# A change to a kernel

A Trainium2 kernel in raw Bass. Each change is traced through the code before it is run; then its result is given, and at the end why.

## The inputs

From the reference program:

~~~python
kernel_name = 'mk_seq_postln_d1_jaxref_r8_6f9bcb'
~~~

The reference program's inputs, by name, type and shape:

~~~text
L0_attn_x: float32 [4, 512, 256]
L0_attn_A_log: float32 [256, 16]
L0_attn_D: float32 [256]
L0_attn_W_x: float32 [96, 256]
L0_attn_W_dt: float32 [256, 64]
L0_attn_b_dt: float32 [256]
L0_ffn_router_w: float32 [256, 8]
L0_ffn_w1: float32 [8, 256, 1024]
L0_ffn_w2: float32 [8, 512, 256]
L0_ffn_w_gate: float32 [256, 1024]
L0_ffn_w_up: float32 [256, 1024]
L0_ffn_w_down: float32 [1024, 256]
~~~

## The kernel

This version passes the check below. Parts that the changes do not touch are left out, as marked.

~~~python
from contextlib import ExitStack
import numpy as np
import concourse.bass as bass
from concourse import mybir
P = 128
NB = 4
L = 512
T = NB * L
D = 256
DT = D // P
NS = 16
GC = P // NS
NG = D // GC
NQ = NG // 4
R = 64
XR = R + 2 * NS
TT = L // P
E = 8
INTER = 512
SI = 1024
NI = SI // P
NBLK = (2 * T) // P + E - 1
REGION = T + P
NLIST = E * REGION + P
ROW = D + 2
TRASH = T
EPS = 1e-5
# ... lines 28 to 31 left out
ACT = mybir.ActivationFunctionType
ALU = mybir.AluOpType
AX = mybir.AxisListType.X
ds = bass.ds
PREP = ["dp", "z0", "z1", "B", "C"]
FIRST_QUAD = ["x0", "x1", "x2", "x3"]
RING = 3
TURN = ["turn0", "turn1"]
GATES = [f"{w}{i}" for i in range(NI) for w in "gu"]
BANK = {"down0": 0, "dp": 1, "z0": 2, "z1": 1, "down1": 0, "turn0": 2, "turn1": 1, "back0": 1, "back1": 2,
        "logits": 0, "C": 1, "x0": 0, "x1": 2, "x2": 0, "x3": 2, "g0": 2, "u0": 0, "tokens": 1, "g1": 2, "u1": 0, "g2": 1, "u2": 2, "ranks": 0,
        "g3": 1, "u3": 2, "g4": 0, "u4": 1, "g5": 2, "u5": 0, "g6": 1, "u6": 2, "g7": 0, "u7": 1}
NWORK = 7
NRAW = 4
LATE = ["down0.2", "down0.3", "down0", "down1"] + [f"down1.{k}" for k in range(4)]
TENSOR_AT = {0: ["down0.2", "dp"], 1: ["down0.3", "z0"], 2: ["z1"], 3: ["turn0", "turn1"], 4: ["down1.0"],
             5: ["down1.1"], 6: ["down1.2"], 7: ["down1.3"], 8: ["back0", "back1"], 10: ["logits"], 11: ["C", "g0"],
             12: ["tokens", "u0"], 13: ["g1"], 14: ["u1"], 16: ["ranks", "g2"], 17: ["u2"], 18: ["g3"], 19: ["u3"],
             20: ["g4"], 21: ["u4"], 22: ["g5"], 23: ["u5"], 24: ["g6"], 25: ["u6"], 26: ["g7"], 27: ["u7"],
             29: ["B", "down0.0"], 30: ["down0.1"]}
SCALAR_AT = {2: ["dp"], 3: ["z0"], 4: ["z1"], 5: ["log"], 7: ["turn0", "turn1"], 9: ["back0", "back1"], 11: ["twin"],
             12: ["logits"], 14: ["g0", "C"], 16: ["g1"], 18: ["g2"], 19: ["ex"], 20: ["g3"], 22: ["g4"], 24: ["g5"],
             26: ["g6"], 28: ["g7"]}
VECTOR_AT = {3: ["down0"], 4: ["turn0", "turn1"], 7: ["delta"], 8: ["dx"], 9: ["down1"], 10: ["back0", "back1"],
             14: ["tokens", "first"], 15: ["u0", "second"], 17: ["u1"], 18: ["ranks"], 19: ["u2", "ex"], 20: ["rows"],
             21: ["u3"], 23: ["u4"], 25: ["u5"], 27: ["u6"], 29: ["u7"]}
POOL_AT = {5: ["rstd"], 16: ["g0"], 17: ["tok"], 20: ["g2"], 21: ["scatter0"], 22: ["scatter1"], 23: ["scatter2"],
           24: ["g4"], 25: ["scatter3"], 26: ["scatter4"], 27: ["scatter5"], 28: ["g6", "scatter6"], 29: ["scatter7"]}
TENSOR_0 = {7: ["dp"], 11: ["z0", "z1"], 20: ["C"], 29: ["B"]}
SCALAR_0 = {9: ["dp"], 12: ["z0"], 13: ["z1"], 14: ["log"], 22: ["C"]}
VECTOR_0 = {16: ["delta"], 18: ["dx"]}
POOL_0 = {}
SHARED_ACT = {22: 0, 24: 1, 26: 2, 28: 3}
SHARED_DVE = {23: 0, 25: 1, 27: 2, 29: 3}
LAST_QUAD_AT = 2
Y1_AT, Y0_AT = 2, 22
RT_STEPS = 21
PREP_STEPS = PREP + ["log", "delta", "dx"]
def side_steps(tables, b, n):
    for name in tables[min(b, 1)].get(n, ()):
        m = b + (1 if name in PREP_STEPS else -2 if name in LATE else -1)
        if 0 <= m < NB:
            yield m, name
LAST, REST = NB - 1, NB - 2
AFTER = ([(REST, "down0.2"), (LAST, "quad"), (REST, "down0.3"), (LAST, "turn0"), (LAST, "turn1")]
         + [(REST, f"down1.{k}") for k in range(3)]
         + [(LAST, "back0"), (LAST, "back1"), (REST, "down1.3"), (LAST, "logits"), (LAST, "g0"), (LAST, "tokens"),
            (LAST, "u0"), (LAST, "g1"), (LAST, "u1"), (LAST, "ranks")]
         + [(LAST, n) for n in GATES[4:]]
         + [(LAST, f"down{i}.{k}") for i in range(2) for k in range(4)])
DVE_GATED = (0, 1, 2, 3, 5, 7)
def count_uses():
    held, uses = [0] * NWORK, {}
    def use(m, name, k):
        held[k] += 1
        uses[m, name] = (k, held[k])
    for name in PREP + FIRST_QUAD:
        if name in BANK:
            use(0, name, BANK[name])
    for b in range(NB):
        for n in range(NG):
            for m, name in side_steps((TENSOR_0, TENSOR_AT), b, n):
                name, _, piece = name.partition(".")
                if piece in ("", "0") and name in BANK:
                    use(m, name, BANK[name])
    k = 1
    for m, name in AFTER:
        name, _, piece = name.partition(".")
        if name != "quad" and piece in ("", "0"):
            use(m, name, k)
            k = (k + 1) % NWORK
    return uses, held
USES, HELD = count_uses()
SCAN_ACT, SETUP_ACT, SCAN_DVE, SETUP_DVE = 3, 7, 5, 9
PACK = [("wp", DT * XR), ("bcsel", 2 * P), ("bdt", DT), ("dpar", DT), ("alog", NG), ("ysel", 4 * 32),
        ("ident", P), ("rw", DT * E), ("rev", E), ("region", E), ("expert", E), ("block", NBLK)]
COL = {}
for _name, _n in PACK:
    COL[_name] = (sum(n for _, n in COL.values()) if COL else 0, _n)
NPACK = sum(n for _, n in PACK)
def program(nc, A, out):
    acc_d = nc.dram_tensor("acc_rows", [T + P, D], F32).ap()
    dd_d = nc.dram_tensor("delta_rows", [NB, 2, DT, 4, GC, 4, L], F32).ap()
    slot_d = nc.dram_tensor("slots", [NLIST, ROW], F32).ap()
    with ExitStack() as ctx:
        top = [(nc.sbuf_base + 63) // 64 * 64]
        def at(name, shape, dt=F32, offset=None):
            size = int(np.prod(shape[1:])) * (2 if dt == BF16 else 4)
            if offset is None:
                offset = top[0]
                top[0] += (size + 31) // 32 * 32
            return nc.alloc_sbuf_tensor_at(name, shape, dt, offset=offset)
        def sem(name):
            return ctx.enter_context(nc.semaphore(name))
        pk = at("pack", [P, NPACK])
        def col(name, rows=P):
            o, n = COL[name]
            return pk[0:rows, o:o + n]
# ... lines 130 to 136 left out
        rstd = at("rstd", [P, TT])
# ... lines 138 to 140 left out
        tok = at("tok", [P, NB, TT], I32)
# ... lines 142 to 152 left out
        ex = at("ex", [P, TT])
# ... lines 154 to 169 left out
        xlo = at("xlo", [P, DT, L], F32R)
        xe_offset = top[0]
        xe = at("xe", [P, 2, TT, ROW])
        wd = at("wd", [P, NI, D])
        th_offset = top[0]
        th = at("th", [P, 2, L])
        gh = at("gh", [P, 2, L])
        act_offset = top[0]
        act = at("act", [P, NI, L])
        wg_hi = at("wg_hi", [P, 2, DT, SI], F32R)
        wg_lo = at("wg_lo", [P, 2, DT, SI], F32R)
        lower_raw = at("lower_raw", [P, 2, P], F32, th_offset)
        wg_raw = at("wg_raw", [P, 2, DT, SI], F32, act_offset)
        epoch = top[0]
        KB = 1024
# ... lines 185 to 187 left out
        rel = at("rel", [P, DT, L], F32, epoch + 56 * KB)
        lnt = at("lnt", [P, DT, L], F32, epoch + 60 * KB)
# ... lines 190 to 193 left out
        xT = at("xT", [P, DT, T], F32, epoch + 88 * KB)
# ... lines 195 to 223 left out
        bank = [ctx.enter_context(nc.psum_tensor(f"bank{k}", [P, L], F32)) for k in range(8)]
# ... lines 225 to 229 left out
        x_in = sem("x_in")
# ... lines 231 to 242 left out
        z_log = sem("z_log")
        delta_ready = sem("delta_ready")
        dx_ready = sem("dx_ready")
        kept = [sem("delta_kept"), sem("dx_kept")]
        wide_in = [[sem(f"wide_{w}_in{k}") for k in range(RING)] for w in ("delta", "dx")]
        first = {n: sem(f"first_{n}") for n in ("exp", "log", "delta", "dx")}
# ... lines 249 to 262 left out
        xhi_ready = sem("xhi_ready")
        picked = sem("picked")
        ex_ready = sem("ex_ready")
        rt_step = sem("rt_step")
        ent_ready = sem("ent_ready")
        scattered = sem("scattered")
        gated_ready = [sem("gated_even_ready"), sem("gated_odd_ready")]
        sums_out = sem("sums_out")
        info_ready = sem("info_ready")
        pads_ready = sem("pads_ready")
        raw_in = [sem(f"raw_in{k}") for k in range(NRAW)]
        early_in = [sem(f"early_in{e}") for e in range(E // 2)]
        hi_split = sem("hi_split")
# ... lines 276 to 300 left out
        def xn_of(k):
            return xe[:, k, :, 0:D]
        def rel_of(m):
            return rel if m else rel_0
        def filled(eng, m, name):
            k, u = USES[m, name]
            eng.wait_ge(full[k], u)
            return shared_banks[k]
        def drain_of(eng, m, name):
            k, u = USES[m, name]
            eng.wait_ge(drained[k], u)
        def drained_by(instr, m, name):
            instr.then_inc(drained[USES[m, name][0]], 1)
        def wide_is_in(eng, what, k):
            eng.wait_ge(wide_in[what][k % RING], 16 * ((k - (NQ, 1)[what]) // RING + 1))
        def kept_with(m):
            return 16 * DT * m, 16 * (1 + DT * m)
        def alone(eng):
            eng.sem_inc(passed, 1)
        def blocks(eng, step):
            rounds = (NBLK - 5) // 4 - 1
            for c in range(4):
                step(0, c)
            for i in range(rounds):
                for c in range(4, 8):
                    step(i, c)
            for c in range(4 * rounds + 4, NBLK):
                step(0, c)
        @block.tensor
        def _(pe):
            def fill(m, name):
                k, u = USES[m, name]
                if u > 1:
                    pe.wait_ge(drained[k], u - 1)
                elif k == 6:
                    pe.wait_ge(bx_ready, NG * NB)
                elif k >= 3:
                    pe.wait_ge(scanned, NG * NB)
                return shared_banks[k]
            def filled_by(mm, m, name):
                mm.then_inc(full[USES[m, name][0]], 1)
            def prep(m, name):
                if name == "dp":
                    pe.wait_ge(x_in, 16 * (m + 1))
                    w = fill(m, name)
                    for k in range(DT):
                        mm = nc.tensor.matmul(w[0:XR, :], col("wp")[:, k * XR:(k + 1) * XR],
                                              xT[:, k, m * L:(m + 1) * L], start=(k == 0), stop=(k == DT - 1))
                elif name in ("z0", "z1"):
                    w = fill(m, name)
                    dt = int(name[1])
                    if dt == 0:
                        drain_of(pe, m, "dp")
                    mm = nc.tensor.matmul(w[:, :], col("bcsel")[0:R, dt * P:(dt + 1) * P], dps[0:R, :], start=True, stop=True)
                elif name == "B":
                    drain_of(pe, m, "dp")
                    if m > 0:
                        pe.wait_ge(bx_ready, NG * m)
                    nc.tensor.matmul(b_p[:, :], col("bcsel")[R:XR, 0:P], dps[R:XR, :], start=True,
                                     stop=True).then_inc(b_ready, 1)
                    return
                else:
                    w = fill(m, name)
                    mm = nc.tensor.matmul(w[:, :], col("bcsel")[R:XR, P:2 * P], dps[R:XR, :], start=True, stop=True)
                filled_by(mm, m, name)
            def sum_quad(b, k):
                pe.wait_ge(hc_ready, NG * b + 4 * k + 4)
                if k % 4 == 0 and b + k > 0:
                    pe.wait_ge(y_taken, DT * b + k // 4)
                for q in range(4):
                    mm = nc.tensor.matmul(yp[32 * q:32 * q + 32, :], col("ysel")[:, (k % 4) * 32:(k % 4) * 32 + 32],
                                          hc[:, (4 * k + q) % 8, :], start=(k % 4 == 0), stop=(k % 4 == 3))
                mm.then_inc(y_quads, 1)
            def post(m, name):
# ... lines 375 to 422 left out
                else:
                    name, piece = name.split(".")
                    i, piece = int(name[4]), int(piece)
                    w = shared_banks[USES[m, name][0]] if piece else fill(m, name)
                    t = piece // 2
                    for k in range(piece % 2 * NI // 2, (piece % 2 + 1) * NI // 2):
                        if i == 0 and t == 0:
                            pe.wait_ge(gated_ready[k % 2], NI // 2 * m + k // 2 + 1)
                        mm = nc.tensor.matmul(w[:, t * D:(t + 1) * D],
                                              act[:, k, (2 * i + t) * P:(2 * i + t + 1) * P], wd[:, k, :],
                                              start=(k == 0), stop=(k == NI - 1))
                    if piece == 3:
                        filled_by(mm, m, name)
            def spread(dst, n, rows):
                dt, k, q = n // 16, n // 4 % 4, n % 4
                r = slice(32 * q, 32 * q + 32)
                return nc.tensor.matmul(dst[:, :], sel[r, k, :], rows[r, dt, :], start=True, stop=True)
            def expand(n):
                if n % 16 == 0:
                    pe.wait_ge((first["delta"], delta_ready)[n // 16], 1)
                if n >= 3:
                    pe.wait_ge(scanned, n - 2)
                spread(da[n % 3], n, rel_0).then_inc(expanded, 1)
# ... lines 446 to 450 left out
            expand(0)
            pe.wait_ge(first["dx"], 1)
            for q in range(4):
                w = fill(0, f"x{q}")
# ... lines 455 to 473 left out
            def turn_rows(i):
                pe.wait_ge(rows_in[i % 4], 16 * (i // 4 + 1))
                if i >= 1:
                    pe.wait_ge(xbT_ready, i)
                for dt in range(DT):
                    mm = nc.tensor.transpose(xt_p[:, dt * P:(dt + 1) * P], xb[:, i % 4, dt * P:(dt + 1) * P], ident)
                mm.then_inc(xt_full, 1)
# ... lines 481 to 498 left out
            def turn_act(i):
                pe.wait_ge(ab_ready, i + 1)
                if i >= 1:
                    pe.wait_ge(aT_ready, i)
                for k in range(INTER // P):
                    mm = nc.tensor.transpose(at_p[:, k * P:(k + 1) * P], ab[:, i % 2, k * P:(k + 1) * P], ident)
                mm.then_inc(at_full, 1)
            def down(i):
                expert = pe.value_load(info[0:1, 0, i:i + 1], min_val=0, max_val=E - 1)
                base = pe.snap(expert * (INTER // P * D))
                pe.wait_ge(aT_ready, i + 1)
                if i >= 2:
                    pe.wait_ge(ob_ready, i - 1)
                for k in range(INTER // P):
                    mm = nc.tensor.matmul(out_p[i % 2][:, 0:D], aT[:, i % 2, k * P:(k + 1) * P],
                                          w2_flat[:, ds(base + k * D, D)], start=(k == 0), stop=(k == INTER // P - 1))
                mm.then_inc(out_full, 1)
# ... lines 516 to 536 left out
        def _(se):
            act_ = nc.scalar.activation
            def prep(m, name):
                if name == "dp":
                    w = filled(se, m, name)
                    drained_by(act_(dps[:, :], w[0:XR, :], ACT.Copy), m, name)
                elif name in ("z0", "z1"):
                    dt = int(name[1])
                    if m > 0:
                        for k in range(2):
                            if kept_with(m - 1)[k]:
                                se.wait_ge(kept[k], kept_with(m - 1)[k])
                    w = filled(se, m, name)
                    rel = rel_of(m)
                    bias = col("bdt")[:, dt:dt + 1]
                    act_(lnt[:, dt, :], w[:, :], ACT.Abs, bias=bias)
                    drained_by(act_(rel[:, dt, :], w[:, :], ACT.Relu, bias=bias), m, name)
                elif name == "log":
                    drain_of(se, m, "z1")
                    act_(lnt[:, :, :], lnt[:, :, :], ACT.Exp, scale=-1.0).then_inc(z_exp, 1)
                    se.wait_ge(z_exp, m + 1)
                    act_(lnt[:, :, :], lnt[:, :, :], ACT.Ln, bias=1.0).then_inc(z_log, 1)
                else:
                    w = filled(se, m, name)
                    if m >= 2:
                        se.wait_ge(hc_ready, NG * (m - 1))
                    drained_by(act_(cc[:, m % 2, :], w[:, :], ACT.Copy), m, name)
            def post(m, name):
                if name in ("turn0", "turn1"):
                    i = int(name[4])
                    se.wait_ge(rstd_ready, m + 1)
                    if m > 0:
                        se.wait_ge(scattered, 128 * m)
                    w = filled(se, m, name)
                    for t in range(2):
                        a = act_(xe[:, 0, 2 * i + t, 0:D], w[:, t * D:(t + 1) * D], ACT.Identity,
                                 bias=nbias[:, 2 * i + t:2 * i + t + 1], scale=rstd[:, 2 * i + t:2 * i + t + 1])
                    drained_by(a, m, name)
                elif name == "twin":
                    drain_of(se, m, "turn1")
                    if m > 0:
                        if m == LAST:
                            se.wait_ge(sums_out, 16 * NB)
                        else:
                            drain_of(se, m - 1, "down1")
                    act_(xn_of(1), xn_of(0), ACT.Copy).then_inc(twin_ready, 1)
                elif name in ("back0", "back1"):
                    dt = int(name[4])
                    w = filled(se, m, name)
                    act_(xhi[:, dt, :], w[:, :], ACT.Copy).then_inc(xhi_ready, 1)
                elif name == "logits":
                    w = filled(se, m, name)
                    drained_by(act_(lgt[:, :], w[0:2 * E, :], ACT.Copy), m, name)
                elif name == "ex":
                    se.wait_ge(picked, m + 1)
                    act_(ex[:, :], gap[:, :], ACT.Exp).then_inc(ex_ready, 1)
                else:
                    i = int(name[1:])
                    w = filled(se, m, name)
                    if i == 0:
                        se.wait_ge(sums_out, 16 * (m + 1))
                    if i >= 2:
                        se.wait_ge(gated_ready[i % 2], NI // 2 * m + i // 2)
                    act_(gh[:, i % 2, :], w[:, :], ACT.Copy, scale=0.5)
                    drained_by(act_(th[:, i % 2, :], w[:, :], ACT.Tanh, scale=0.5), m, name)
            se.wait_ge(packed, 16)
            act_(aneg[:, :], col("alog"), ACT.Exp).then_inc(const_ready, 1)
            act_(rw[:, :, 0, :], col("rw").rearrange("p (k e) -> p k e", e=E), ACT.Copy).then_inc(const_ready, 1)
            se.wait_ge(lower_in, 16)
            act_(lower[:, :, :], lower_raw[:, :, :], ACT.Copy).then_inc(const_ready, 1)
            for name in ("dp", "z0", "z1"):
                prep(0, name)
            drain_of(se, 0, "z1")
            for dt in range(DT):
                act_(lnt[:, dt, :], lnt[:, dt, :], ACT.Exp, scale=-1.0).then_inc((first["exp"], z_exp)[dt], 1)
            for dt in range(DT):
                se.wait_ge((first["exp"], z_exp)[dt], 1)
                act_(lnt[:, dt, :], lnt[:, dt, :], ACT.Ln, bias=1.0).then_inc((first["log"], z_log)[dt], 1)
            se.wait_ge(b_ready, 1)
            act_(bb[:, :], b_p[:, :], ACT.Copy).then_inc(bb_ready, 1)
            act_(ex[:, :], col("alog")[:, 0:TT], ACT.Exp)
            se.wait_ge(dconst, SCAN_DVE)
# ... lines 619 to 638 left out
            def split(j):
                e, k = divmod(j, DT)
                if e < E // 2:
                    se.wait_ge(early_in[e], 16)
                    if e < 2:
                        se.wait_ge(scanned, NG * NB)
                    else:
                        se.wait_ge(decay_ready, NG * NB)
                    raw = w1[:, E - 1 - e, 1, k, :].bitcast(F32)
                else:
                    se.wait_ge(raw_in[(j - E) % NRAW], 16 * ((j - E) // NRAW + 1))
                    filled(se, LAST, "u7" if e < 6 else "down1")
                    raw = w1_raw[:, (j - E) % NRAW, :]
                act_(w1[:, E - 1 - e, 0, k, :], raw, ACT.Copy).then_inc(hi_split, 1)
# ... lines 653 to 665 left out
            def rows(i):
                se.wait_ge(xt_full, i + 1)
                if i >= 2:
                    se.wait_ge(up_full, i - 1)
                act_(xbT[:, i % 2, 0, :, :].rearrange("p k t -> p (k t)"), xt_p[:, 0:D],
                     ACT.Copy).then_inc(xb_hi_ready, 1)
            def silu(i):
                se.wait_ge(gate_full, i + 1)
                if i >= 2:
                    se.wait_ge(ab_ready, i - 1)
                else:
                    se.wait_ge(lo_split, E + NRAW + 1)
                act_(sg[:, i % 2, :], gate_p[i % 2][:, :], ACT.Silu).then_inc(sg_ready, 1)
            def scale(i):
                se.wait_ge(out_full, i + 1)
                se.wait_ge(list_in[i % 8], 16 * (i // 8 + 1))
                if i >= 2:
                    se.wait_ge(added, 16 * (i - 1))
                if i == 0:
                    se.wait_ge(sums_out, 16 * (NB + 1))
                act_(ob[:, i % 2, :], out_p[i % 2][:, 0:D], ACT.Copy,
                     scale=lst[:, i % 8, 1:2]).then_inc(ob_ready, 1)
            rows(0)
            rows(1)
# ... lines 690 to 705 left out
                             bias=fin_nb[:, j:j + 1], scale=fin_rs[:, j:j + 1])
                a.then_inc(fin_ready, 1)
        @block.vector
        def _(ve_):
            tt = nc.vector.tensor_tensor
            chain = {"k": 0}
            def prep(m, name):
                if name == "delta":
                    ve_.wait_ge(z_log, m + 1)
                    tt(out=rel[:, :, :], in0=rel[:, :, :], in1=lnt[:, :, :], op=ALU.add).then_inc(delta_ready, 1)
                else:
                    ve_.wait_ge(delta_ready, m + 1)
                    ve_.wait_ge(x_in, 16 * (m + 1))
                    tt(out=lnt[:, :, :], in0=rel[:, :, :], in1=xT[:, :, m * L:(m + 1) * L],
                       op=ALU.mult).then_inc(dx_ready, 1)
            def drive(k):
                b = k // NQ
                ve_.wait_ge(b_ready, b + 1)
                wide_is_in(ve_, 1, k)
                at_ = wide[1][k % RING]
                wide_b = b_p[:, :].unsqueeze(1).to_broadcast([P, 4, L])
                tt(out=at_[:, :, :], in0=at_[:, :, :], in1=wide_b, op=ALU.mult).then_inc(bx_ready, 8 if k == 1 else 4)
            def drive_first(q):
                ve_.wait_ge(bb_ready, 1)
                w = filled(ve_, 0, f"x{q}")
                drained_by(tt(out=wide[1][0][:, q, :], in0=w[:, :], in1=bb[:, :], op=ALU.mult), 0, f"x{q}")
            def scan(b, n):
                ve_.wait_ge(decay_ready, NG * b + n + 1)
                if NG * b + n < 4:
                    drain_of(ve_, 0, f"x{n}")
                else:
                    ve_.wait_ge(bx_ready, NG * b + n + 1)
                if NG * b + n >= 4:
                    ve_.wait_ge(hc_ready, NG * b + n - 3)
                nc.vector.tensor_tensor_scan(out=h[:, n % 4, :], data0=da[(NG * b + n) % 3][:, :],
                                             data1=wide[1][(NG * b + n) // 4 % RING][:, n % 4, :],
                                             initial=0.0, op0=ALU.mult, op1=ALU.add).then_inc(scanned, 1)
            def take_y(b, dt):
                ve_.wait_ge(y_quads, NQ * b + 4 * dt + 4)
                nc.vector.scalar_tensor_tensor(out=rT[:, dt, :], in0=xT[:, dt, b * L:(b + 1) * L],
                                               scalar=dp1[:, dt:dt + 1], in1=yp[:, :], op0=ALU.mult,
                                               op1=ALU.add).then_inc(y_taken, 1)
            def post(m, name):
                def link(instr):
                    chain["k"] += 1
                    instr.then_inc(rt_step, 1)
                    ve_.wait_ge(rt_step, RT_STEPS * m + chain["k"])
                def per_token(ap):
                    return ap.unsqueeze(2).to_broadcast([P, TT, E])
                def per_expert(ap):
                    return ap.unsqueeze(1).to_broadcast([P, TT, E])
# ... lines 757 to 813 left out
                    link(tt(out=pr[:, :, :, :], in0=oh[:, :, :, :], in1=rank, op=ALU.mult))
                    link(nc.vector.tensor_reduce(out=posf[:, :, :], in_=pr[:, :, :, :], axis=AX, op=ALU.add))
                    assert chain["k"] == RT_STEPS, chain
                    nc.vector.tensor_copy(pos[:, m, :, :], posf[:, :, :]).then_inc(ent_ready, 1)
                elif name[0] == "u":
                    i = int(name[1:])
                    drain_of(ve_, m, f"g{i}")
                    w = filled(ve_, m, name)
                    drained_by(nc.vector.scalar_tensor_tensor(out=act[:, i, :], in0=th[:, i % 2, :], scalar=1.0,
                                                              in1=w[:, :], op0=ALU.add, op1=ALU.mult), m, name)
                    if i % 2 and m < LAST:
                        gate(m, i)
                else:
                    i = int(name[4])
                    in_place = m >= REST
                    if in_place:
                        ve_.wait_ge(scattered, 128 * (m + 1))
                    w = filled(ve_, m, name)
                    two = w[:, :].rearrange("p (t d) -> p t d", d=D)
                    sums = gh[:, i, :].rearrange("p (t d) -> p t d", d=D)
                    x4 = xe[:, 1, 2 * i:2 * i + 2, 0:D]
                    drained_by(tt(out=x4 if in_place else sums, in0=two, in1=x4, op=ALU.add), m, name)
            def gate(m, i):
                drain_of(ve_, m, f"u{i}")
                tt(out=act[:, i, :], in0=act[:, i, :], in1=gh[:, i % 2, :],
                   op=ALU.mult).then_inc(gated_ready[i % 2], 1)
            nc.vector.memset(mhalf[:, :], -0.5).then_inc(dconst, 1)
            ve_.wait_ge(packed, 16)
            nc.vector.tensor_copy(offs[:, 0, :], region).then_inc(dconst, 1)
            nc.vector.tensor_scalar_add(dp1[:, :], col("dpar"), 1.0).then_inc(dconst, 1)
            ve_.wait_ge(const_ready, 2)
            nc.vector.tensor_scalar_mul(aneg[:, :], aneg[:, :], -1.0).then_inc(dconst, 1)
            tt(out=rw[:, :, 1, :], in0=col("rw").rearrange("p (k e) -> p k e", e=E),
               in1=rw[:, :, 0, :].bitcast(F32), op=ALU.subtract).then_inc(dconst, 1)
            ve_.wait_ge(x_in, 16)
            for dt in range(DT):
                ve_.wait_ge((first["log"], z_log)[dt], 1)
                tt(out=rel_0[:, dt, :], in0=rel_0[:, dt, :], in1=lnt[:, dt, :],
                   op=ALU.add).then_inc((first["delta"], delta_ready)[dt], 1)
                ve_.wait_ge((first["delta"], delta_ready)[dt], 1)
                tt(out=lnt[:, dt, :], in0=rel_0[:, dt, :], in1=xT[:, dt, 0:L],
                   op=ALU.mult).then_inc((first["dx"], dx_ready)[dt], 1)
            ve_.wait_ge(dconst, SCAN_DVE)
            for b in range(NB):
                if b == 1:
                    ve_.wait_ge(dconst, SETUP_DVE)
                for n in range(NG):
# ... lines 861 to 863 left out
                        drive((NG * b + n) // 4)
                    scan(b, n)
                    if n == Y1_AT and b > 0:
                        take_y(b - 1, 1)
                    if n == Y0_AT:
                        take_y(b, 0)
                    for m, name in side_steps((VECTOR_0, VECTOR_AT), b, n):
                        (prep if name in PREP_STEPS else post)(m, name)
                    if b == 0 and n in SHARED_DVE:
                        side, k = divmod(SHARED_DVE[n], DT)
                        ve_.wait_ge(const_ready, SCAN_ACT + SHARED_DVE[n] + 1)
                        tt(out=wg_lo[:, side, k, :], in0=wg_raw[:, side, k, :],
                           in1=wg_hi[:, side, k, :].bitcast(F32), op=ALU.subtract).then_inc(dconst, 1)
            def split(j):
                e, k = divmod(j, DT)
                ve_.wait_ge(hi_split, j + 1)
                at_ = w1[:, E - 1 - e, :, k, :]
                raw = at_[:, 1, :].bitcast(F32) if e < E // 2 else w1_raw[:, (j - E) % NRAW, :]
                tt(out=at_[:, 1, :], in0=raw, in1=at_[:, 0, :].bitcast(F32), op=ALU.subtract).then_inc(lo_split, 1)
            split(0)
            split(1)
# ... lines 885 to 890 left out
                split(j)
            for name in ("back0", "back1"):
                post(LAST, name)
            post(REST, "down1")
            for name in ("tokens", "first", "second", "u0", "ex", "ranks", "rows"):
                post(LAST, name)
            gate(LAST, 0)
            post(LAST, "u1")
            gate(LAST, 1)
            blk = {"k": 0}
            def info_link(instr):
                blk["k"] += 1
                instr.then_inc(info_step, 1)
                ve_.wait_ge(info_step, blk["k"])
            def by_expert(ap):
                return ap.unsqueeze(1).to_broadcast([1, NBLK, E])
            def by_block(ap):
                return ap.unsqueeze(2).to_broadcast([1, NBLK, E])
# ... lines 909 to 931 left out
                                                     in1=btc[:, 5, :], op0=ALU.mult, op1=ALU.add))
            info_link(tt(out=btc[:, 7, :], in0=btc[:, 6, :], in1=btc[:, 1, :], op=ALU.mult))
            info_link(nc.vector.tensor_copy(info[:, 0, :], btc[:, 2, :]))
            nc.vector.tensor_scalar_add(info[:, 1, :], btc[:, 7, :], float(E * REGION)).then_inc(info_ready, 1)
            for i in range(2, NI):
                post(LAST, f"u{i}")
                if i in DVE_GATED:
                    gate(LAST, i)
            for j in range(4, 12):
                split(j)
            post(LAST, "down0")
            def rows_lo(i):
                ve_.wait_ge(xb_hi_ready, i + 1)
                at_ = xbT[:, i % 2, :, :, :].rearrange("p s k t -> p s (k t)")
                tt(out=at_[:, 1, :], in0=xt_p[:, 0:D], in1=at_[:, 0, :].bitcast(F32),
                   op=ALU.subtract).then_inc(xbT_ready, 1)
            def gated(i):
                ve_.wait_ge(sg_ready, i + 1)
                ve_.wait_ge(up_full, i + 1)
                if i >= 2:
                    ve_.wait_ge(at_full, i - 1)
                else:
                    ve_.wait_ge(lo_split, E + NRAW + 2)
                tt(out=ab[:, i % 2, :], in0=up_p[i % 2][:, :], in1=sg[:, i % 2, :], op=ALU.mult).then_inc(ab_ready, 1)
            def turned(i):
                ve_.wait_ge(at_full, i + 1)
                if i >= 2:
                    ve_.wait_ge(out_full, i - 1)
                nc.vector.tensor_copy(aT[:, i % 2, :], at_p[:, :]).then_inc(aT_ready, 1)
# ... lines 961 to 989 left out
        def _(po):
            def rstd_of(lo_, hi_, done, k, buffers):
# ... lines 992 to 994 left out
                alone(po)
                po.tensor_scalar(out=ve[:, r], in0=var, scalar1=EPS, scalar2=None, op0=ALU.add).then_inc(rs_step, 1)
                own = 1 if mv is fin_mv else 0
                po.wait_ge(rs_step, 2 * k + 1 + own)
                po.tensor_tensor(out=rstd[:, r], in0=ve[:, r], in1=mhalf[:, r], op=ALU.pow)
                po.tensor_scalar(out=nbias[:, r], in0=mean, scalar1=-1.0, scalar2=None,
                                 op0=ALU.mult).then_inc(rs_step, 1)
                po.wait_ge(rs_step, 2 * k + 2 + own)
                alone(po)
                po.tensor_tensor(out=nbias[:, r], in0=nbias[:, r], in1=rstd[:, r], op=ALU.mult).then_inc(done, 1)
            def post(m, name):
                if name == "rstd":
                    po.wait_ge(stats, 2 * (m + 1))
                    if m > 0:
                        drain_of(po, m - 1, "turn1")
                    rstd_of(0, TT, rstd_ready, m, (mv, ve, mhalf, rstd, nbias))
                elif name == "tok":
                    if m > 0:
                        po.wait_ge(scattered, 128 * m)
                    po.tensor_copy(xe[:, :, :, D:D + 1].squeeze(3).bitcast(I32),
                                   tok[:, m, :].unsqueeze(1).to_broadcast([P, 2, TT])).then_inc(tok_ready, 1)
                elif name[0] == "g":
                    i = int(name[1:])
                    drain_of(po, m, f"u{i}")
                    alone(po)
                    po.tensor_tensor(out=act[:, i, :], in0=act[:, i, :], in1=gh[:, i % 2, :],
                                     op=ALU.mult).then_inc(gated_ready[i % 2], 1)
                else:
                    k, t = divmod(int(name[7:]), TT)
                    if k + t == 0:
                        po.wait_ge(tok_ready, m + 1)
                    if k == 1:
                        po.wait_ge(twin_ready, m + 1)
                    po.wait_ge(ent_ready, m + 1)
                    alone(po)
                    po.indirect_dma_start(out=slot_d, in_=xe[:, k, t, :], in_offset=None,
                                          out_offset=bass.IndirectOffsetOnAxis(ap=pos[:, m, k, t:t + 1], axis=0)
                                          ).then_inc(scattered, 16)
            po.wait_ge(dconst, 2)
            for b in range(NB):
                if b == 1:
                    po.wait_ge(tok_in, 16)
                for n in range(NG):
# ... lines 1038 to 1043 left out
                    po.tensor_tensor(out=hc[:, n % 8, :], in0=h[:, n % 4, :], in1=cc[:, b % 2, :],
                                     op=ALU.mult).then_inc(hc_ready, 1)
                    for m, name in side_steps((POOL_0, POOL_AT), b, n):
                        post(m, name)
            post(LAST, "rstd")
            post(LAST, "tok")
            for j in range(2 * TT):
                post(LAST, f"scatter{j}")
            for i in range(NI):
                if i not in DVE_GATED:
                    post(LAST, f"g{i}")
            def add(i):
                po.wait_ge(ob_ready, i + 1)
                if i >= 1:
                    po.wait_ge(added, 16 * i)
                alone(po)
                po.indirect_dma_start(out=acc_d, in_=ob[:, i % 2, :], in_offset=None, compute_op=ALU.add,
                                      out_offset=bass.IndirectOffsetOnAxis(ap=lst[:, i % 8, 0:1].bitcast(I32), axis=0)
                                      ).then_inc(added, 16)
            po.wait_ge(sums_out, 16 * (NB + 1))
            for i in range(NBLK - 1):
                add(i)
# ... lines 1066 to 1071 left out
        def _(sp):
            sp.dma_start(pk[:, :], A["pack"]).then_inc(packed, 16)
            sp.dma_start(xT[:, :, 0:L], A["xT"][:, :, 0:L]).then_inc(x_in, 16)
            sp.dma_start(sel[:, :, :], A["sel"]).then_inc(sel_in, 16)
            sp.dma_start(lower_raw[:, :, :], A["lower"]).then_inc(lower_in, 16)
            sp.dma_start(tok[:, :, :], A["tok"]).then_inc(tok_in, 16)
            def rows_to(m, what, dt, done):
                sp.dma_start(dd_d[m, what, dt].rearrange("k c q l -> q (k c) l"), (rel, lnt)[what][:, dt, :]
                             ).then_inc(done, 16)
            def keep(m, what):
                sp.wait_ge((delta_ready, dx_ready)[what], m + 1)
                for dt in range(DT):
                    rows_to(m, what, dt, kept[what])
# ... lines 1085 to 1094 left out
                sp.dma_start(wide[what][k % RING][:, :, :].rearrange("p q l -> p (q l)"),
                             dd_d[b, what, c // 4, c % 4].rearrange("c q l -> c (q l)").unsqueeze(0)
                             .to_broadcast([NS, GC, 4 * L])).then_inc(wide_in[what][k % RING], 16)
            def rows_of(table, m):
                return table[m * L:(m + 1) * L, :].rearrange("(t p) d -> p t d", p=P)
            def store(m):
                src = gh[:, :, :].rearrange("p i (t d) -> p (i t) d", d=D) if m < REST else xn_of(1)
                drain_of(sp, m, "down1")
                alone(sp)
                sp.dma_start(rows_of(acc_d, m), src).then_inc(sums_out, 16)
            sp.wait_ge(first["dx"], 1)
            rows_to(0, 1, 0, first_kept)
            load_wide(1, 1)
            load_wide(2, 1)
            sp.wait_ge(dx_ready, 1)
            rows_to(0, 1, 1, kept[1])
            for b in range(1, NB):
                sp.wait_ge(x_in, 16 * b)
                sp.dma_start(xT[:, :, b * L:(b + 1) * L], A["xT"][:, :, b * L:(b + 1) * L]).then_inc(x_in, 16)
            sp.dma_start(wg_raw[:, :, :, :], A["wgu"]).then_inc(shared_in, 16)
            sp.dma_start(acc_d[T:T + P, :], A["empty"][:, 0:D]).then_inc(sums_out, 16)
            sp.dma_start(slot_d[E * REGION:NLIST, :], A["empty"]).then_inc(padded, 16)
            sp.dma_start(wd[:, :, :], A["wd"]).then_inc(down_in, 16)
            def load_early(e):
                sp.dma_start(w1[:, E - 1 - e, 1, :, :].bitcast(F32), A["w1"][:, e, :, :]).then_inc(early_in[e], 16)
            def load_piece(j):
                if j >= E + NRAW:
                    sp.wait_ge(lo_split, j - NRAW + 1)
                sp.dma_start(w1_raw[:, (j - E) % NRAW, :],
                             A["w1"][:, j // DT, j % DT, :]).then_inc(raw_in[(j - E) % NRAW], 16)
            def load_w2(lo_, hi_):
                sp.dma_start(w2[:, lo_:hi_, :, :], A["w2"][:, lo_:hi_, :, :]).then_inc(w2_in, 16)
# ... lines 1127 to 1155 left out
            def pad(e):
                row = sp.value_load(pads[0:1, e:e + 1], min_val=0, max_val=E * REGION - P)
                sp.dma_start(slot_d[ds(row, P), :], A["empty"]).then_inc(padded, 16)
# ... lines 1159 to 1161 left out
            def list_row(i):
                return sp.value_load(info[0:1, 1, i:i + 1], min_val=0, max_val=NLIST - P)
            def fetch(i):
                row = list_row(i)
                if i >= 4:
                    sp.wait_ge(xt_full, i - 3)
                if i >= 8:
                    sp.wait_ge(added, 16 * (i - 7))
                alone(sp)
                sp.dma_start(xb[:, i % 4, :], slot_d[ds(row, P), 0:D]).then_inc(rows_in[i % 4], 16)
                sp.dma_start(lst[:, i % 8, :], slot_d[ds(row, P), D:ROW]).then_inc(list_in[i % 8], 16)
# ... lines 1173 to 1194 left out
def kernel(**inputs):
# ... lines 1196 to 1199 left out
    def tiles(a):
        return np.ascontiguousarray(a.reshape(-1, P, a.shape[-1]).transpose(1, 0, 2))
# ... lines 1202 to 1222 left out
    for name, v in (("rev", E - np.arange(E)), ("region", REGION * np.arange(E)), ("expert", np.arange(E)),
                    ("block", np.arange(NBLK))):
        parts[name] = np.tile(v.astype(np.float32), (P, 1))
# ... lines 1226 to 1234 left out
        "xT": tiles(x.reshape(T, D).T),
# ... lines 1236 to 1246 left out
    args = {n: nc.dram_tensor(f"in_{n}", a.shape, mybir.dt.from_np(a.dtype), kind="ExternalInput").ap()
            for n, a in arrays.items()}
    out = nc.dram_tensor("out", (T, D), F32, kind="ExternalOutput").ap()
# ... lines 1250 to 1253 left out
~~~

## The check

Each version is built for the chip and then run in the instruction-level simulator with its race detector on. The run must end, and the outputs must be finite and agree with the reference within bounds. A version can fail by a data race, a semaphore race, a deadlock, NaN or inf, wrong values, a read of memory that it has not written, or a refusal by the build. The simulator fills memory that was never written with NaN and refuses most reads of bytes that still belong to an earlier tile.

## Change 1, to the kernel above

~~~diff
--- before.py
+++ after.py
@@ -39,28 +39,28 @@
 TURN = ["turn0", "turn1"]
 GATES = [f"{w}{i}" for i in range(NI) for w in "gu"]
 BANK = {"down0": 0, "dp": 1, "z0": 2, "z1": 1, "down1": 0, "turn0": 2, "turn1": 1, "back0": 1, "back1": 2,
-        "logits": 0, "C": 1, "x0": 0, "x1": 2, "x2": 0, "x3": 2, "g0": 2, "u0": 0, "tokens": 1, "g1": 2, "u1": 0, "g2": 1, "u2": 2, "ranks": 0,
-        "g3": 1, "u3": 2, "g4": 0, "u4": 1, "g5": 2, "u5": 0, "g6": 1, "u6": 2, "g7": 0, "u7": 1}
+        "logits": 0, "C": 1, "x0": 0, "x1": 2, "x2": 0, "x3": 2, "tokens": 1, "ranks": 0}
+BANK |= {f"g{i}": 2 - i % 2 for i in range(NI)} | {f"u{i}": 0 for i in range(NI)}
 NWORK = 7
 NRAW = 4
 LATE = ["down0.2", "down0.3", "down0", "down1"] + [f"down1.{k}" for k in range(4)]
 TENSOR_AT = {0: ["down0.2", "dp"], 1: ["down0.3", "z0"], 2: ["z1"], 3: ["turn0", "turn1"], 4: ["down1.0"],
              5: ["down1.1"], 6: ["down1.2"], 7: ["down1.3"], 8: ["back0", "back1"], 10: ["logits"], 11: ["C", "g0"],
-             12: ["tokens", "u0"], 13: ["g1"], 14: ["u1"], 16: ["ranks", "g2"], 17: ["u2"], 18: ["g3"], 19: ["u3"],
-             20: ["g4"], 21: ["u4"], 22: ["g5"], 23: ["u5"], 24: ["g6"], 25: ["u6"], 26: ["g7"], 27: ["u7"],
+             12: ["tokens", "u0"], 13: ["g1"], 14: ["u1"], 15: ["g2"], 16: ["u2"], 17: ["ranks", "g3"], 18: ["u3"],
+             19: ["g4"], 20: ["u4"], 21: ["g5"], 22: ["u5"], 23: ["g6"], 24: ["u6"], 25: ["g7"], 26: ["u7"],
              29: ["B", "down0.0"], 30: ["down0.1"]}
 SCALAR_AT = {2: ["dp"], 3: ["z0"], 4: ["z1"], 5: ["log"], 7: ["turn0", "turn1"], 9: ["back0", "back1"], 11: ["twin"],
-             12: ["logits"], 14: ["g0", "C"], 16: ["g1"], 18: ["g2"], 19: ["ex"], 20: ["g3"], 22: ["g4"], 24: ["g5"],
-             26: ["g6"], 28: ["g7"]}
-VECTOR_AT = {3: ["down0"], 4: ["turn0", "turn1"], 7: ["delta"], 8: ["dx"], 9: ["down1"], 10: ["back0", "back1"],
-             14: ["tokens", "first"], 15: ["u0", "second"], 17: ["u1"], 18: ["ranks"], 19: ["u2", "ex"], 20: ["rows"],
-             21: ["u3"], 23: ["u4"], 25: ["u5"], 27: ["u6"], 29: ["u7"]}
-POOL_AT = {5: ["rstd"], 16: ["g0"], 17: ["tok"], 20: ["g2"], 21: ["scatter0"], 22: ["scatter1"], 23: ["scatter2"],
-           24: ["g4"], 25: ["scatter3"], 26: ["scatter4"], 27: ["scatter5"], 28: ["g6", "scatter6"], 29: ["scatter7"]}
+             12: ["logits"], 13: ["g0"], 14: ["C"], 15: ["g1"], 17: ["g2"], 18: ["ex"], 19: ["g3"], 21: ["g4"],
+             23: ["g5"], 25: ["g6"], 27: ["g7"]}
+VECTOR_AT = {3: ["down0"], 4: ["turn0", "turn1"], 9: ["down1"], 10: ["back0", "back1"], 13: ["tokens", "first"],
+             14: ["u0", "second"], 15: ["v0"], 16: ["u1"], 17: ["v1"], 18: ["u2", "ranks"], 19: ["ex", "v2"],
+             20: ["rows", "u3"], 21: ["v3"], 22: ["u4"], 23: ["v4"], 24: ["u5"], 25: ["v5"], 26: ["u6"], 27: ["v6"],
+             28: ["u7"], 29: ["v7"]}
+POOL_AT = {5: ["rstd"], 7: ["delta"], 9: ["dx"], 17: ["tok"], 21: ["scatter0"], 22: ["scatter1"], 23: ["scatter2"],
+           24: ["scatter3"], 25: ["scatter4"], 26: ["scatter5"], 27: ["scatter6"], 28: ["scatter7"]}
 TENSOR_0 = {7: ["dp"], 11: ["z0", "z1"], 20: ["C"], 29: ["B"]}
 SCALAR_0 = {9: ["dp"], 12: ["z0"], 13: ["z1"], 14: ["log"], 22: ["C"]}
-VECTOR_0 = {16: ["delta"], 18: ["dx"]}
-POOL_0 = {}
+POOL_0 = {16: ["delta"], 18: ["dx"]}
 SHARED_ACT = {22: 0, 24: 1, 26: 2, 28: 3}
 SHARED_DVE = {23: 0, 25: 1, 27: 2, 29: 3}
 LAST_QUAD_AT = 2
@@ -79,7 +79,6 @@
             (LAST, "u0"), (LAST, "g1"), (LAST, "u1"), (LAST, "ranks")]
          + [(LAST, n) for n in GATES[4:]]
          + [(LAST, f"down{i}.{k}") for i in range(2) for k in range(4)])
-DVE_GATED = (0, 1, 2, 3, 5, 7)
 def count_uses():
     held, uses = [0] * NWORK, {}
     def use(m, name, k):
@@ -173,7 +172,7 @@
         wd = at("wd", [P, NI, D])
         th_offset = top[0]
         th = at("th", [P, 2, L])
-        gh = at("gh", [P, 2, L])
+        sums = at("sums", [P, 2, L])
         act_offset = top[0]
         act = at("act", [P, NI, L])
         wg_hi = at("wg_hi", [P, 2, DT, SI], F32R)
@@ -266,7 +265,7 @@
         rt_step = sem("rt_step")
         ent_ready = sem("ent_ready")
         scattered = sem("scattered")
-        gated_ready = [sem("gated_even_ready"), sem("gated_odd_ready")]
+        th_ready = sem("th_ready")
         sums_out = sem("sums_out")
         info_ready = sem("info_ready")
         pads_ready = sem("pads_ready")
@@ -427,7 +426,7 @@
                     t = piece // 2
                     for k in range(piece % 2 * NI // 2, (piece % 2 + 1) * NI // 2):
                         if i == 0 and t == 0:
-                            pe.wait_ge(gated_ready[k % 2], NI // 2 * m + k // 2 + 1)
+                            drain_of(pe, m, f"g{k}")
                         mm = nc.tensor.matmul(w[:, t * D:(t + 1) * D],
                                               act[:, k, (2 * i + t) * P:(2 * i + t + 1) * P], wd[:, k, :],
                                               start=(k == 0), stop=(k == NI - 1))
@@ -593,12 +592,11 @@
                 else:
                     i = int(name[1:])
                     w = filled(se, m, name)
-                    if i == 0:
-                        se.wait_ge(sums_out, 16 * (m + 1))
                     if i >= 2:
-                        se.wait_ge(gated_ready[i % 2], NI // 2 * m + i // 2)
-                    act_(gh[:, i % 2, :], w[:, :], ACT.Copy, scale=0.5)
-                    drained_by(act_(th[:, i % 2, :], w[:, :], ACT.Tanh, scale=0.5), m, name)
+                        drain_of(se, m, f"u{i - 2}")
+                    elif m > 0:
+                        drain_of(se, m - 1, f"u{i + NI - 2}")
+                    act_(th[:, i % 2, :], w[:, :], ACT.Tanh, scale=0.5).then_inc(th_ready, 1)
             se.wait_ge(packed, 16)
             act_(aneg[:, :], col("alog"), ACT.Exp).then_inc(const_ready, 1)
             act_(rw[:, :, 0, :], col("rw").rearrange("p (k e) -> p k e", e=E), ACT.Copy).then_inc(const_ready, 1)
@@ -709,15 +707,6 @@
         def _(ve_):
             tt = nc.vector.tensor_tensor
             chain = {"k": 0}
-            def prep(m, name):
-                if name == "delta":
-                    ve_.wait_ge(z_log, m + 1)
-                    tt(out=rel[:, :, :], in0=rel[:, :, :], in1=lnt[:, :, :], op=ALU.add).then_inc(delta_ready, 1)
-                else:
-                    ve_.wait_ge(delta_ready, m + 1)
-                    ve_.wait_ge(x_in, 16 * (m + 1))
-                    tt(out=lnt[:, :, :], in0=rel[:, :, :], in1=xT[:, :, m * L:(m + 1) * L],
-                       op=ALU.mult).then_inc(dx_ready, 1)
             def drive(k):
                 b = k // NQ
                 ve_.wait_ge(b_ready, b + 1)
@@ -817,26 +806,29 @@
                     nc.vector.tensor_copy(pos[:, m, :, :], posf[:, :, :]).then_inc(ent_ready, 1)
                 elif name[0] == "u":
                     i = int(name[1:])
-                    drain_of(ve_, m, f"g{i}")
+                    ve_.wait_ge(th_ready, NI * m + i + 1)
                     w = filled(ve_, m, name)
                     drained_by(nc.vector.scalar_tensor_tensor(out=act[:, i, :], in0=th[:, i % 2, :], scalar=1.0,
                                                               in1=w[:, :], op0=ALU.add, op1=ALU.mult), m, name)
-                    if i % 2 and m < LAST:
-                        gate(m, i)
+                elif name[0] == "v":
+                    i = int(name[1:])
+                    drain_of(ve_, m, f"u{i}")
+                    w = filled(ve_, m, f"g{i}")
+                    drained_by(nc.vector.scalar_tensor_tensor(out=act[:, i, :], in0=w[:, :], scalar=0.5,
+                                                              in1=act[:, i, :], op0=ALU.mult, op1=ALU.mult),
+                               m, f"g{i}")
                 else:
                     i = int(name[4])
                     in_place = m >= REST
                     if in_place:
                         ve_.wait_ge(scattered, 128 * (m + 1))
+                    elif m > 0:
+                        ve_.wait_ge(sums_out, 16 * (m + 1))
                     w = filled(ve_, m, name)
                     two = w[:, :].rearrange("p (t d) -> p t d", d=D)
-                    sums = gh[:, i, :].rearrange("p (t d) -> p t d", d=D)
+                    summed = sums[:, i, :].rearrange("p (t d) -> p t d", d=D)
                     x4 = xe[:, 1, 2 * i:2 * i + 2, 0:D]
-                    drained_by(tt(out=x4 if in_place else sums, in0=two, in1=x4, op=ALU.add), m, name)
-            def gate(m, i):
-                drain_of(ve_, m, f"u{i}")
-                tt(out=act[:, i, :], in0=act[:, i, :], in1=gh[:, i % 2, :],
-                   op=ALU.mult).then_inc(gated_ready[i % 2], 1)
+                    drained_by(tt(out=x4 if in_place else summed, in0=two, in1=x4, op=ALU.add), m, name)
             nc.vector.memset(mhalf[:, :], -0.5).then_inc(dconst, 1)
             ve_.wait_ge(packed, 16)
             nc.vector.tensor_copy(offs[:, 0, :], region).then_inc(dconst, 1)
@@ -867,8 +859,8 @@
                         take_y(b - 1, 1)
                     if n == Y0_AT:
                         take_y(b, 0)
-                    for m, name in side_steps((VECTOR_0, VECTOR_AT), b, n):
-                        (prep if name in PREP_STEPS else post)(m, name)
+                    for m, name in side_steps(({}, VECTOR_AT), b, n):
+                        post(m, name)
                     if b == 0 and n in SHARED_DVE:
                         side, k = divmod(SHARED_DVE[n], DT)
                         ve_.wait_ge(const_ready, SCAN_ACT + SHARED_DVE[n] + 1)
@@ -894,9 +886,8 @@
             post(REST, "down1")
             for name in ("tokens", "first", "second", "u0", "ex", "ranks", "rows"):
                 post(LAST, name)
-            gate(LAST, 0)
-            post(LAST, "u1")
-            gate(LAST, 1)
+            for name in ("v0", "u1", "v1"):
+                post(LAST, name)
             blk = {"k": 0}
             def info_link(instr):
                 blk["k"] += 1
@@ -935,8 +926,7 @@
             nc.vector.tensor_scalar_add(info[:, 1, :], btc[:, 7, :], float(E * REGION)).then_inc(info_ready, 1)
             for i in range(2, NI):
                 post(LAST, f"u{i}")
-                if i in DVE_GATED:
-                    gate(LAST, i)
+                post(LAST, f"v{i}")
             for j in range(4, 12):
                 split(j)
             post(LAST, "down0")
@@ -1013,12 +1003,16 @@
                         po.wait_ge(scattered, 128 * m)
                     po.tensor_copy(xe[:, :, :, D:D + 1].squeeze(3).bitcast(I32),
                                    tok[:, m, :].unsqueeze(1).to_broadcast([P, 2, TT])).then_inc(tok_ready, 1)
-                elif name[0] == "g":
-                    i = int(name[1:])
-                    drain_of(po, m, f"u{i}")
+                elif name == "delta":
+                    po.wait_ge(z_log, m + 1)
+                    po.tensor_tensor(out=rel[:, :, :], in0=rel[:, :, :], in1=lnt[:, :, :],
+                                     op=ALU.add).then_inc(delta_ready, 1)
+                elif name == "dx":
+                    po.wait_ge(delta_ready, m + 1)
+                    po.wait_ge(x_in, 16 * (m + 1))
                     alone(po)
-                    po.tensor_tensor(out=act[:, i, :], in0=act[:, i, :], in1=gh[:, i % 2, :],
-                                     op=ALU.mult).then_inc(gated_ready[i % 2], 1)
+                    po.tensor_tensor(out=lnt[:, :, :], in0=rel[:, :, :], in1=xT[:, :, m * L:(m + 1) * L],
+                                     op=ALU.mult).then_inc(dx_ready, 1)
                 else:
                     k, t = divmod(int(name[7:]), TT)
                     if k + t == 0:
@@ -1049,9 +1043,6 @@
             post(LAST, "tok")
             for j in range(2 * TT):
                 post(LAST, f"scatter{j}")
-            for i in range(NI):
-                if i not in DVE_GATED:
-                    post(LAST, f"g{i}")
             def add(i):
                 po.wait_ge(ob_ready, i + 1)
                 if i >= 1:
@@ -1098,7 +1089,7 @@
             def rows_of(table, m):
                 return table[m * L:(m + 1) * L, :].rearrange("(t p) d -> p t d", p=P)
             def store(m):
-                src = gh[:, :, :].rearrange("p i (t d) -> p (i t) d", d=D) if m < REST else xn_of(1)
+                src = sums[:, :, :].rearrange("p i (t d) -> p (i t) d", d=D) if m < REST else xn_of(1)
                 drain_of(sp, m, "down1")
                 alone(sp)
                 sp.dma_start(rows_of(acc_d, m), src).then_inc(sums_out, 16)
~~~

### Trace

1. Hunks in order.
 - BANK: even g in bank 2, odd g in bank 1, every u in bank 0; tokens 1, ranks 0.
 - Tables: g2..u7 on PE move one step earlier; scalar and vector entries shift; new names v0..v7 on vector; delta and dx move to Pool, VECTOR_0 goes, POOL_0 gains 16 and 18.
 - DVE_GATED removed.
 - gh is replaced by sums, same shape and place; gated_ready is replaced by th_ready.
 - down waits for the drain of g{k}.
 - Scalar g: no gh copy, no sums_out wait; Tanh increments th_ready only.
 - Vector: prep removed; u waits on th_ready; v multiplies PSUM g by act and drains g; down writes sums behind a sums_out wait.
 - Last-batch lists use v; Pool loses its g gating and gains delta and dx; store reads sums.

2. Arithmetic and operands. Old: act=(th+1)*u, times gh=0.5g. New v: `in0=w[:, :], scalar=0.5, in1=act[:, i, :]`, giving 0.5·g·(th+1)·u, the same value up to rounding. One tensor input is PSUM and the output is fp32 SBUF, so the Trainium skill's PSUM page (at most one PSUM tensor input for VectorE) is respected. Pool delta and dx touch rel, lnt and xT, all SBUF.

3. Does th_ready count correctly? Scalar increments once per g in order, so g_i of m brings it to 8m+i+1. Vector waits for `NI * m + i + 1`: m=0,i=0 → 1; m=1,i=3 → 12; m=3,i=7 → 32. Only Tanh increments it.

4. Is a th slot overwritten too early? g2 waits for the drain of u0, g7 for u5. g0 of m=1 waits for `u{i + NI - 2}` = u6 of m=0, the last reader of slot 0; g1 waits for u7. At m=0 the slots are fresh. lower_raw lies under th; scalar read it during setup, and the PE fill that the first Tanh waits for comes behind PE's wait on `const_ready`, which covers that read.

5. Can g's bank be refilled while scalar or vector reads it? v_i drains g_i. It waits on u_i's drain, u_i waited on th_ready, so Tanh has finished. No simultaneous scalar and vector read of that bank arises. Each fill waits for `drained[k], u - 1`, so the drains of a bank are serial and no foreign increment can satisfy a threshold early.

6. Deadlock in batches b≥1, m=b-1. The placement of expand in PE's loop is left out. The unchanged PE 12 tokens wait on scalar 14's C shows that the transform stream leads the side work enough to reach step 14 from PE step 12. Side work two steps ahead is therefore reachable, and da's three slots allow it.
 - PE 12 tokens, bank 1: waits for C, scalar 14. Scalar 13 g0 needs only PE 11's fill. Vector, now waiting for tokens at 13, has completed scan 13; scalar 14 needs 12 scans of this batch. It proceeds.
 - PE 13 g1, bank 1: tokens drained, vector 13.
 - PE 14 u1, bank 0: u0 drained, vector 14, which needs g0's Tanh (scalar 13) and u0 (PE 12).
 - PE 15 g2, bank 2: v0, vector 15.
 - PE 16 u2: u1, vector 16; its Tanh is scalar 15, fed by PE 13.

7. The awkward middle: PE 17 ranks uses bank 0 after u2. Vector 18 lists `["u2", "ranks"]`, u2 first. u2 needs PE 16 and scalar 17 (g2 from PE 15, u0 drained at 14). So u2 drains, PE fills ranks, vector takes it. PE 17 g3, bank 1, needs v1 at vector 17. PE 18 u3 needs ranks drained at 18. Were ranks listed before u2 there would be a cycle; it is not.

8. The tail. PE 19 g4 needs v2 (19); PE 20 u4 needs u3 (20), whose Tanh is scalar 19; PE 21 g5 needs v3 (21); PE 25 g7 needs v5 (25); PE 26 u7 needs u6 (26). Vector 28 takes u7, 29 v7. PE 29 down0.0 needs u7's drain and g0..g3; PE 30 down0.1 needs g4..g7, the last at vector 29. Next batch, dp in bank 1 needs v7 and z0 in bank 2 needs v6. All lie at most one step ahead.

9. Last batch, rotation over seven banks: g0→0, tokens→1, u0→2, g1→3, u1→4, ranks→5, g2→6, u2→0, g3→1, u3→2, g4→3. u2 now needs v0. Vector order is u0, ex, ranks, rows, v0, u1, v1; ranks is filled on PE before g2 and u2, so v0 is reachable. g4 needs v1. u7→3 needs v4, down0→4 needs u4, down1→5 needs g5's v5. Vector reaches each before its next wait. Scalar's order of these is left out, but its new waits (u drains) are no later than the former gate waits.

10. act as PE reads it: down waits `drain_of(pe, m, f"g{k}")` for k 0..3 in piece 0 and 4..7 in piece 1. The drain is attached to v's write of act, so the bytes are final. u0 of m+1 overwrites act[0] after its own fill, and PE finishes matmuls in program order, behind down1 of m.

11. sums. Vector writes it for m=0 and m=1 only. For m=1 it waits for `sums_out, 16 * (m + 1)` = 32, which is the empty-row store plus store(0), both complete; store(1) cannot exist before down1 of m=1. store waits on down1's drain, and down0's write precedes it on vector. m=2 writes in place. The old scalar wait at g0 protected gh, no longer written; twin of the last batch still waits for 64.

12. Late weights over th and sums: if w1 falls there, split for e≥6 waits for down1 filled, which follows v7; twin's 64 covers store(1)'s read, and vector's split follows hi_split.

13. Pool delta and dx. delta waits `z_log, m + 1`; Ln follows Relu on scalar, with z1's drain awaited in between. dx waits on delta_ready, then x_in. Rewriting by the next z0 waits on kept, which follows SP's waits for delta_ready and dx_ready. At b=0, Pool 16 needs scalar 14's log and vector may run on only four scans, with nothing in log needing it. dx moves from step 8 to 9, still in quad 2, so no additional wide load is required. delta has no alone(po); pow in rstd_of has none either after a wait, and nothing printed makes it an ordering device.

14. Vector lost its x_in waits for b≥1, yet take_y reads xT for b≥1. It waits for y_quads from PE, and PE waited for `x_in, 16 * (m + 1)` in dp of that batch earlier. The order holds transitively.

15. Leftover names: printed lines contain no gh, gated_ready or DVE_GATED after the change; parts of kernel and post are left out. No fault was found. The riskiest new access is vector's late read of g in PSUM beside PE's refill of the bank, closed by `m, f"g{i}")` draining in v and fill's u-1 wait. The forecast is a pass, with residual risk in the reordered waits around steps 12 to 18.

Verdict before the run: it passes the check (chance of passing: 84 in 100).

### Result

The version passed the check.

## Why change 1 passed

A near version deadlocked:

~~~text
DeadlockException: Deadlock detected!
simulate(): machine quiescent with 45 timeline(s) still parked — deadlock:
  core 0 I-10073: parked on SemWait { wait: SyncWait { sync_type: semaphore, id: 147, ant_name: Some("scanned"), wait_mode: sem_ge_imm, wait_value: Some(52), wait_reg: None }, receive_overhead_ns: 0 }
  core 0 I-381: parked on SemWait { wait: SyncWait { sync_type: semaphore, id: 118, ant_name: Some("work_drained0"), wait_mode: sem_ge_imm, wait_value: Some(6), wait_reg: None }, receive_overhead_ns: 29 }
~~~

From that version to this one:

~~~diff
--- before.py
+++ after.py
@@ -54,5 +54,5 @@
              23: ["g5"], 25: ["g6"], 27: ["g7"]}
 VECTOR_AT = {3: ["down0"], 4: ["turn0", "turn1"], 9: ["down1"], 10: ["back0", "back1"], 13: ["tokens", "first"],
-             14: ["u0", "second"], 15: ["v0"], 16: ["u1"], 17: ["v1"], 18: ["ranks", "u2"], 19: ["ex", "v2"],
+             14: ["u0", "second"], 15: ["v0"], 16: ["u1"], 17: ["v1"], 18: ["u2", "ranks"], 19: ["ex", "v2"],
              20: ["rows", "u3"], 21: ["v3"], 22: ["u4"], 23: ["v4"], 24: ["u5"], 25: ["v5"], 26: ["u6"], 27: ["v6"],
              28: ["u7"], 29: ["v7"]}
~~~

The schedule could most easily break where `"ranks"` now shares bank 0 with every u. On the tensor queue u2 is filled at step 16 and ranks at step 17. `fill` makes ranks wait for the previous user of its bank, so the vector queue must drain u2 before it waits for ranks. `18: ["u2", "ranks"]` does that.

The near version had `["ranks", "u2"]`. Bank 0's uses are x0, x2, logits, u0, u1, u2, ranks, so ranks is use 7 and its fill waits for `work_drained0` at 6, which is u2's drain. That is the wait parked as I-381, likely the tensor queue's ranks fill. Vector sits in `filled` for ranks with u2 behind it in its in-order queue: a cycle. With `NG` = 32, vector had then done 32 + 19 = 51 scans, and I-10073 waits for `scanned` 52, the next one; it is a bystander, likely Pool or another reader of that scan.

The deciding rule comes from the code: `pe.wait_ge(drained[k], u - 1)` plus in-order queues. In the kernel before the change vector also took ranks (18) before u2 (19), but u2 was in bank 2 and ranks was filled at 16, before u2 at 17, so nothing crossed.

On a chip. No chip run of this version is shown, and a pass in the simulator leaves that open.

The trace in hindsight. Step 7 decided it: it orders u2 before ranks and names the cycle that the opposite order gives, which the near version's message shows. Step 6 has a false phrase, "Scalar 13 g0 needs only PE 11's fill": for m > 0 it also waits on `drain_of(se, m - 1, f"u{i + NI - 2}")`, u6 of the batch before, as step 4 itself says; that drain came at vector step 26, so nothing changes. Steps 6, 9 and 12 lean on left-out lines: where expand is placed, scalar's order in the last batch, and where w1 lies. The pass settles those doubts for the simulator.

To carry over. When a change puts more tiles on one PSUM bank whose refill waits for the previous drain, compare for each step the order in which the filling queue fills that bank with the order in which the draining queue takes those tiles.
